# A change to a kernel

A Trainium2 kernel in raw Bass. Each change is traced through the code before it is run; then its result is given, and at the end why.

## The inputs

From the reference program:

~~~python
kernel_name = 'mk_flamingo_gated_d1_seqx_r4_ab3ac4'
~~~

The reference program's inputs, by name, type and shape:

~~~text
x: float32 [4, 512, 512]
ctx_2048: float32 [4, 512, 512]
g_xattn: float32 [1]
g_ffn: float32 [1]
L0_ffn_Wg: float32 [512, 8]
L0_ffn_w1: float32 [8, 512, 2048]
L0_ffn_w2: float32 [8, 2048, 512]
~~~

## The kernel

This version passes the check below. Parts that the changes do not touch are left out, as marked.

~~~python
from contextlib import ExitStack
import concourse.bass as bass
from concourse import mybir
F32 = mybir.dt.float32
F16 = mybir.dt.float16
I32 = mybir.dt.int32
ALU = mybir.AluOpType
ACT = mybir.ActivationFunctionType
X = mybir.AxisListType.X
P = 128
B, T, D = 4, 512, 512
E, F = 8, 2048
S = B * T
C = 640
MT = T // P
NT = S // P
KD = D // P
NF = F // P
NS = C // P
HALF = C // 2
EPS = 1e-5
FP8_MAX = 448.0
ACT_EPS, W_EPS = 1e-4, 1e-6
EXPONENT = 0x7F800000
TOP_MANTISSA = 0x00400000
SNAP = 2.0 ** 20
SNAP_MIN = 1.5 * 2.0 ** 14
W_TOP = 32.0
W_LEAST = 2.0 ** -100
GATE_SCALE = 2.0 ** 14
SKIP = 4096.0
def need(eng, sem, value):
    if not isinstance(value, int) or value > 0:
        eng.wait_ge(sem, value)
def alone(eng, sem):
    eng.sem_inc(sem, 1)
class Chain:
    def __init__(self, eng, sem, base, steps):
        self.eng, self.sem, self.base, self.steps, self.n = eng, sem, base, steps, 0
    def step(self, ins):
        ins.then_inc(self.sem, 1)
        self.n += 1
        self.eng.wait_ge(self.sem, self.base + self.n)
    def end(self):
        assert self.n == self.steps, (self.n, self.steps)
def build(nc, x, ctx_in, g_xattn, g_ffn, wg, w1, w2, out, xsplit):
    with ExitStack() as stack:
        def sb(name, shape, dt):
            return stack.enter_context(nc.sbuf_tensor(name, shape, dt))
        def ps(name, shape, dt):
            return stack.enter_context(nc.psum_tensor(name, shape, dt))
        def sem(name):
            return stack.enter_context(nc.semaphore(name))
# ... lines 54 to 61 left out
        w1_stage = sb("w1_stage", [P, KD, F], F32)
        w2_stage = sb("w2_stage", [P, NF, D], F32)
        w1_split = sb("w1_split", [P, 2, KD, F], F16)
        KB = 256
        region = sb("region", [P, 102 * KB], F32)
        def cut(start_kib, kib, dt=F32):
            piece = region[:, start_kib * KB:(start_kib + kib) * KB]
            return piece if dt == F32 else piece.bitcast(dt)
# ... lines 70 to 75 left out
        xq = cut(32, 8)
        snap = cut(40, 8)
        cq = cut(48, 8)
        xqT = cut(56, 8).rearrange("p (k t) -> p k t", k=KD)
        cqT = cut(64, 8).rearrange("p (k t) -> p k t", k=KD)
# ... lines 81 to 83 left out
        logits, prob, chosen, count_a, count_b, pos = (
            cut(96, 3)[:, j * NT * E:(j + 1) * NT * E].rearrange("p (i e) -> p i e", i=NT) for j in range(6))
        ident32 = cut(99, 1)[:, 0:P]
        ident16 = sb("ident16", [P, P], F16)
        before = sb("before", [P, P], F16)
# ... lines 89 to 93 left out
        tanhs = sb("tanhs", [P, 2], F32)
# ... lines 95 to 100 left out
        rstd = sb("rstd", [P, MT], F32)
# ... lines 102 to 110 left out
        x_deq = sb("x_deq", [P, MT, KD], F32)
        x_up = sb("x_up", [P, MT, KD], F32)
        c_top = sb("c_top", [P, MT * KD], F32)
        c_all = sb("c_all", [P, MT * KD], F32)
        c_deq = sb("c_deq", [P, MT, KD], F32)
        c_up = sb("c_up", [P, MT * KD], F32)
# ... lines 117 to 135 left out
        w_scale = sb("w_scale", [P, 2], F32)
        w_unscale = sb("w_unscale", [P, 2], F32)
        above = cut(32, 4).rearrange("p (i e f) -> p i e f", i=NT, e=E)
        equal = cut(36, 4).rearrange("p (i e f) -> p i e f", i=NT, e=E)
        mm1 = [ps(f"mm1_{i}", [P, 2, 512], F32) for i in range(2)]
        mm2 = [ps(f"mm2_{i}", [P, D], F32) for i in range(2)]
        marks_ps = ps("marks_ps", [P, 512], F32)
        xT_ps = ps("xT_ps", [P, 2 * KD, P], F16)
        turn = [mm1[k // 2][:, k % 2, :] for k in range(KD)]
        prod = mm2
        logit_ps = marks_ps[:, 0:MT * E].rearrange("p (m e) -> p m e", m=MT)
        within_ps = marks_ps[:, 0:NT * E].rearrange("p (i e) -> p i e", i=NT)
        total_ps = mm1[0][:, 0, 0:NT * E].rearrange("p (i e) -> p i e", i=NT)
        found_ps = marks_ps[:, 0:NS * 3].rearrange("p (s c) -> p s c", s=NS)
        names = """x_first x_rest ctx_landed consts_in w1_in0 w1_in1 w1_in2 w1_in3 w2_in0 w2_in1
        w2_in2 w2_in3 rows_out split_out split_free const_base consts tanh_ready
        ln1 var1 std1_ready centred ctop ctop_all xq_ready cq_ready xT_turned cT_turned xqT_ready
        cqT_ready prod_done prod_read ln2 var2 std2_ready norm_scale xn_ready xn_hi split_ready
        xnT_turned xnT_ready logits_done logits_read route exp_in exp_out chosen_ready counts_done
        pool_passed dve_passed picked onehot_ready found_done found_read idx_ready
        peak1_in peak1_out peak2_in peak2_out scale1_ready scale2_ready scaling
        peaked now_ready w1_hi w1_lo w2_hi w2_lo mm1_done hidden_hi hidden_done mm2_done combined
        turned_slots xT_ready""".split()
        q = {n: sem(n) for n in names}
        w1_in = [q[f"w1_in{k}"] for k in range(KD)]
        w2_in = [q[f"w2_in{k}"] for k in range(KD)]
        x_got = [sem(f"x_got{s}") for s in range(NS)]
        acc_got = [sem(f"acc_got{s}") for s in range(NS)]
        rows_back = [sem(f"rows_back{s}") for s in range(NS)]
        LN1_STEPS, LN2_STEPS = 24, 7
        FIND_STEPS, SCALE_STEPS = 3, 3
        WF = NF // KD
        block = stack.enter_context(nc.Block())
        @block.sync
        def _(sp):
            sp.dma_start(x_all[:, 0:MT, :], x_t[:, 0:MT, :]).then_inc(q["x_first"], 16)
            sp.dma_start(cq.rearrange("p (m d) -> p m d", m=MT), ctx_t[0]).then_inc(q["ctx_landed"], 16)
            sp.dma_start(x_all[:, MT:NT, :], x_t[:, MT:NT, :]).then_inc(q["x_rest"], 16)
            def load_w1(e, after):
                for k in range(KD):
                    if after is not None:
                        sp.wait_ge(q["w1_lo"], after + k + 1)
                    sp.dma_start(w1_stage[:, k, :], w1_t[e, :, k, :]).then_inc(w1_in[k], 16)
            def load_w2(e, after):
                for k in range(KD):
                    if after is not None:
                        sp.wait_ge(q["w2_lo"], after + WF * (k + 1))
                    sp.dma_start(w2_stage[:, WF * k:WF * (k + 1), :],
                                 w2_t[e, :, WF * k:WF * (k + 1), :]).then_inc(w2_in[k], 16)
            def store(b):
                sp.wait_ge(q["split_ready"], b + 1)
                sp.dma_start(out_t[b], x_all[:, bass.ds(b * MT, MT), :]).then_inc(q["rows_out"], 16)
                sp.dma_start(xsplit_t[b], xn_split.rearrange("p m h d -> p m (h d)")).then_inc(q["split_out"], 16)
                sp.wait_ge(q["split_out"], 16 * b + 16)
                sp.sem_inc(q["split_free"], 1)
            load_w1(0, None)
            load_w2(0, None)
            sp.sem_inc(q["split_free"], 1)
            with nc.sync.Fori(1, B) as b:
                sp.wait_ge(q["cT_turned"], b * KD)
                sp.dma_start(cq.rearrange("p (m d) -> p m d", m=MT), ctx_t[b]).then_inc(q["ctx_landed"], 16)
                store(b - 1)
            store(B - 1)
            with nc.sync.Fori(0, E - 1) as e:
                load_w1(e + 1, e * KD)
                load_w2(e + 1, e * NF)
        @block.gpsimd
        def _(pool):
# ... lines 204 to 221 left out
            def context_peaks(b):
                pool.wait_ge(q["ctop"], b + 1)
                alone(pool, q["pool_passed"])
                nc.gpsimd.partition_all_reduce(c_all[:, :], c_top[:, :], P,
                                               bass.bass_isa.ReduceOp.max).then_inc(q["ctop_all"], 1)
            context_peaks(0)
            with nc.gpsimd.Fori(1, B) as b:
                context_peaks(b)
            def weight_peak(j, n):
                pool.wait_ge(q[f"peak{j + 1}_in"], n + 1)
                alone(pool, q["pool_passed"])
                nc.gpsimd.partition_all_reduce(peak_all[:, j:j + 1], peak[:, j:j + 1], P,
                                               bass.bass_isa.ReduceOp.max).then_inc(q[f"peak{j + 1}_out"], 1)
            def gather_x(n):
                pool.wait_ge(q["idx_ready"], n + 1)
                alone(pool, q["pool_passed"])
                for s in range(NS):
                    pool.indirect_dma_start(
                        x_slots[:, s, :], None, xsplit,
                        bass.IndirectOffsetOnAxis(ap=row_next[:, s:s + 1], axis=0)).then_inc(x_got[s], 16)
            def gather_acc():
                for s in range(NS):
                    pool.indirect_dma_start(
                        acc[:, s, :], None, out_rows,
                        bass.IndirectOffsetOnAxis(ap=row_next[:, s:s + 1], axis=0)).then_inc(acc_got[s], 16)
            def scatter(e, s):
                pool.wait_ge(q["combined"], e * NS + s + 2)
                alone(pool, q["pool_passed"])
                pool.indirect_dma_start(
                    out_rows, bass.IndirectOffsetOnAxis(ap=back_now[:, s:s + 1], axis=0), acc[:, s, :], None,
                    bounds_check=S - 1, oob_is_err=False).then_inc(rows_back[s], 16)
            weight_peak(0, 0)
            pool.wait_ge(q["rows_out"], 16 * B)
            pool.wait_ge(q["split_out"], 16 * B)
            weight_peak(1, 0)
            gather_x(0)
            gather_acc()
            with nc.gpsimd.Fori(0, E - 1) as e:
                weight_peak(0, e + 1)
                gather_x(e + 1)
                for s in range(NS - 1):
                    scatter(e, s)
                weight_peak(1, e + 1)
                scatter(e, NS - 1)
# ... lines 266 to 270 left out
                scatter(E - 1, s)
            for s in range(NS):
                pool.wait_ge(rows_back[s], 16 * E)
        @block.tensor
        def _(pe):
            def turn_inputs(b):
                pe.wait_ge(q["xq_ready"], b + 1)
                for k in range(KD):
                    for m in range(MT):
                        mm = pe.transpose(turn[k][:, m * P:(m + 1) * P], xq[:, (m * KD + k) * P:(m * KD + k + 1) * P],
                                          ident32[:, :])
                    mm.then_inc(q["xT_turned"], 1)
                pe.wait_ge(q["cq_ready"], b + 1)
                for k in range(KD):
                    pe.wait_ge(q["xqT_ready"], b * KD + k + 1)
                    for m in range(MT):
                        mm = pe.transpose(turn[k][:, m * P:(m + 1) * P], cq[:, (m * KD + k) * P:(m * KD + k + 1) * P],
                                          ident32[:, :])
                    mm.then_inc(q["cT_turned"], 1)
                pe.wait_ge(q["cqT_ready"], b * KD + KD)
            def attend(b):
                for m in range(MT):
                    pe.wait_ge(q["prod_read"], b * MT + m + 1)
                    for k in range(KD):
                        mm = pe.matmul(prod[m % 2][:, :], xqT[:, k, m * P:(m + 1) * P], cqT[:, k, :],
                                       start=(k == 0), stop=(k == KD - 1))
                    mm.then_inc(q["prod_done"], 1)
            def router(b):
                pe.wait_ge(q["xn_ready"], b + 1)
                for k in range(KD):
                    for m in range(MT):
                        mm = pe.transpose(turn[k][:, m * P:(m + 1) * P], xn[:, m, k * P:(k + 1) * P], ident32[:, :])
                    mm.then_inc(q["xnT_turned"], 1)
                pe.wait_ge(q["xnT_ready"], b * KD + KD)
                pe.wait_ge(q["logits_read"], b + 1)
                for m in range(MT):
                    for k in range(KD):
                        mm = pe.matmul(logit_ps[:, m, :], xnT[:, k, m * P:(m + 1) * P], wg_sb[:, k, :],
                                       start=(k == 0), stop=(k == KD - 1))
                mm.then_inc(q["logits_done"], 1)
            pe.wait_ge(q["consts"], 1)
            pe.wait_ge(q["consts_in"], 48)
# ... lines 313 to 323 left out
            def find(n, i):
                if i == 0:
                    pe.wait_ge(q["found_read"], n + 1)
                pe.wait_ge(q["onehot_ready"], n * NT + i + 1)
                for s in range(NS):
                    mm = pe.matmul(found_ps[:, s, :], onehot[:, i % 2, s * P:(s + 1) * P], marks_now[:, i, :],
                                   start=(i == 0 and s == 0), stop=(i == NT - 1), skip_group_check=True)
                mm.then_inc(q["found_done"], 1)
            def turn_slots(n, s):
                pe.wait_ge(x_got[s], 16 * n + 16)
                need(pe, q["xT_ready"], n * NS + s)
                for j in range(2 * KD):
                    mm = pe.transpose(xT_ps[:, j, :], x_slots[:, s, j * P:(j + 1) * P], ident16[:, :])
                mm.then_inc(q["turned_slots"], 1)
            for i in range(NT):
                find(0, i)
            for s in range(NS):
                turn_slots(0, s)
            def expert(e, last):
                pe.wait_ge(q["w1_lo"], e * KD + KD)
                pe.wait_ge(q["xT_ready"], e * NS + NS)
                for f in range(NF):
                    pe.wait_ge(q["hidden_done"], e * NF + f + 1)
                    cols = slice(f * P, (f + 1) * P)
                    for k in range(KD):
                        for wh, xh in ((0, 0), (0, 1), (1, 0)):
                            for c in range(2):
                                mm = pe.matmul(mm1[f % 2][:, c, 0:HALF], w1_split[:, wh, k, cols],
                                               xT[:, xh * KD + k, c * HALF:(c + 1) * HALF],
                                               start=(k == 0 and wh + xh == 0), stop=(k == KD - 1 and wh == 1))
                    mm.then_inc(q["mm1_done"], 1)
                    if not last:
                        find(e + 1, f)
                for s in range(NS):
                    if s != 1:
                        pe.wait_ge(q["combined"], e * NS + max(s, 1))
                    for f in range(NF):
                        if s == 0:
                            pe.wait_ge(q["w2_lo"], e * NF + f + 1)
                            pe.wait_ge(q["hidden_done"], e * NF + f + 3)
                        for hh, wh in ((0, 0), (0, 1), (1, 0)):
                            mm = pe.matmul(mm2[s % 2][:, :], hidden[:, hh, f, s * P:(s + 1) * P], w2_split[:, wh, f, :],
                                           start=(f == 0 and hh + wh == 0), stop=(f == NF - 1 and hh == 1))
                    mm.then_inc(q["mm2_done"], 1)
                    if not last:
                        turn_slots(e + 1, s)
# ... lines 370 to 372 left out
        @block.scalar
        def _(act):
            def x_tile(b, m):
                return x_all[:, bass.ds(b * MT + m, 1), :].rearrange("p o d -> p (o d)")
            act.wait_ge(q["consts_in"], 48)
            nc.scalar.activation(tanhs[:, :], gains[:, :], ACT.Tanh).then_inc(q["tanh_ready"], 1)
            def copy_turned(b, turned, done, dst):
                for k in range(KD):
                    act.wait_ge(turned, b * KD + k + 1)
                    nc.scalar.activation(dst[:, k, :], turn[k], ACT.Copy).then_inc(done, 1)
            def centre(b):
                act.wait_ge(q["var1"], b + 1)
                nc.scalar.activation(std[:, :], var_eps[:, :], ACT.Sqrt).then_inc(q["std1_ready"], 1)
                for m in range(MT):
                    last = nc.scalar.activation(xq[:, m * D:(m + 1) * D], x_tile(b, m), ACT.Identity,
                                                bias=neg_mean[:, m:m + 1])
                last.then_inc(q["centred"], 1)
                copy_turned(b, q["xT_turned"], q["xqT_ready"], xqT)
            def normalise(b):
                act.wait_ge(q["var2"], b + 1)
                nc.scalar.activation(std_b[:, :], var_eps2[:, :], ACT.Sqrt).then_inc(q["std2_ready"], 1)
                act.wait_ge(q["norm_scale"], b + 1)
                act.wait_ge(q["split_free"], b + 1)
                for m in range(MT):
                    last = nc.scalar.activation(xn[:, m, :], x_tile(b, m), ACT.Identity, bias=shift[:, m:m + 1],
                                                scale=rstd_b[:, m:m + 1])
                last.then_inc(q["xn_ready"], 1)
                act.wait_ge(q["xn_ready"], b + 1)
                nc.scalar.activation(xn_split[:, :, 0, :], xn[:, :, :], ACT.Copy).then_inc(q["xn_hi"], 1)
                copy_turned(b, q["xnT_turned"], q["xnT_ready"], xnT)
            centre(0)
            with nc.scalar.Fori(1, B) as b:
                centre(b)
                normalise(b - 1)
            normalise(B - 1)
            act.wait_ge(q["exp_in"], 1)
            nc.scalar.activation(prob[:, :, :], prob[:, :, :], ACT.Exp).then_inc(q["exp_out"], 1)
            def split_w1(n, k):
                act.wait_ge(q["scale1_ready"], n + 1)
                nc.scalar.activation(w1_split[:, 0, k, :], w1_stage[:, k, :], ACT.Copy,
                                     scale=w_scale[:, 0:1]).then_inc(q["w1_hi"], 1)
            def copy_slots(n, s):
                act.wait_ge(q["turned_slots"], n * NS + s + 1)
                nc.scalar.activation(xT[:, :, s * P:(s + 1) * P], xT_ps[:, :, :], ACT.Copy).then_inc(q["xT_ready"], 1)
            for k in range(KD):
                split_w1(0, k)
            for s in range(NS):
                copy_slots(0, s)
            def expert(e, last):
                for f in range(NF):
                    act.wait_ge(q["mm1_done"], e * NF + f + 1)
                    nc.scalar.activation(hidden[:, 0, f, :].rearrange("p (c h) -> p c h", c=2),
                                         mm1[f % 2][:, :, 0:HALF], ACT.Relu).then_inc(q["hidden_hi"], 1)
                    if f == 0:
                        act.wait_ge(q["scale2_ready"], e + 1)
                    nc.scalar.activation(w2_split[:, 0, f, :], w2_stage[:, f, :], ACT.Copy,
                                         scale=w_scale[:, 1:2]).then_inc(q["w2_hi"], 1)
                if not last:
                    for s in range(NS):
                        if s < KD:
                            split_w1(e + 1, s)
                        copy_slots(e + 1, s)
            with nc.scalar.Fori(0, E - 1) as e:
                expert(e, False)
            expert(E - 1, True)
        @block.vector
        def _(dve):
            V = nc.vector
            dve.sem_inc(q["prod_read"], 2)
            dve.sem_inc(q["logits_read"], 1)
            dve.sem_inc(q["hidden_done"], 2)
            dve.sem_inc(q["combined"], 1)
            dve.sem_inc(q["found_read"], 1)
            def x_tile(b, m):
                return x_all[:, bass.ds(b * MT + m, 1), :].rearrange("p o d -> p (o d)")
            def over(ap, n):
                return ap.unsqueeze(len(ap.shape)).broadcast_to(list(ap.shape) + [n])
            def blocks(ap):
                return ap.rearrange("p (j d) -> p j d", d=P)
            def round_fp8(ch, data, done=None):
                ch.step(V.tensor_scalar(snap.bitcast(I32), data.bitcast(I32), EXPONENT, TOP_MANTISSA,
                                        ALU.bitwise_and, ALU.bitwise_or))
                ch.step(V.tensor_scalar(snap, snap, SNAP, SNAP_MIN, ALU.mult, ALU.max))
                ch.step(V.tensor_tensor(data, data, snap, ALU.add))
                last = V.tensor_tensor(data, data, snap, ALU.subtract)
                if done is None:
                    ch.step(last)
                else:
                    last.then_inc(done, 1)
            def refine(ch, var, start, work, result):
                ch.step(V.reciprocal(work, start))
                ch.step(V.tensor_tensor(work, var, work, ALU.mult))
                ch.step(V.tensor_tensor(work, start, work, ALU.add))
                ch.step(V.reciprocal(work, work))
                ch.step(V.tensor_scalar(result, work, 2.0, None, ALU.mult))
            def quantise(b, landed):
                ch = Chain(dve, q["ln1"], b * LN1_STEPS, LN1_STEPS)
                dve.wait_ge(landed, 16)
                for m in range(MT):
                    last = V.bn_stats(bn[:, m, :], x_tile(b, m))
                ch.step(last)
                alone(dve, q["dve_passed"])
                for m in range(MT):
                    last = V.bn_aggr(mv[:, m, :], bn[:, m, :])
                ch.step(last)
                V.tensor_scalar(neg_mean[:, :], mv[:, :, 0], -1.0, None, ALU.mult)
                V.tensor_scalar(var_eps[:, :], mv[:, :, 1], EPS, None, ALU.add).then_inc(q["var1"], 1)
                dve.wait_ge(q["ctx_landed"], 16 * b + 16)
                V.tensor_reduce(c_top[:, :], blocks(cq), X, ALU.max, apply_absolute_value=True).then_inc(q["ctop"], 1)
                dve.wait_ge(q["std1_ready"], b + 1)
                refine(ch, var_eps[:, :], std[:, :], std2[:, :], rstd[:, :])
                dve.wait_ge(q["centred"], b + 1)
                top = x_top[:, :, :]
                ch.step(V.tensor_reduce(top.rearrange("p m k -> p (m k)"), blocks(xq), X, ALU.max,
                                        apply_absolute_value=True))
                ch.step(V.tensor_tensor(top, top, over(rstd[:, :], KD), ALU.mult))
                ch.step(V.tensor_scalar(x_safe[:, :, :], top, ACT_EPS, None, ALU.max))
                V.tensor_scalar(x_deq[:, :, :], x_safe[:, :, :], 1.0 / FP8_MAX, None, ALU.mult)
                ch.step(V.reciprocal(x_up[:, :, :], x_safe[:, :, :]))
                ch.step(V.scalar_tensor_tensor(x_up[:, :, :], x_up[:, :, :], FP8_MAX, over(rstd[:, :], KD),
                                               ALU.mult, ALU.mult))
                ch.step(V.tensor_tensor(blocks(xq), blocks(xq), over(x_up[:, :, :].rearrange("p m k -> p (m k)"), P),
                                        ALU.mult))
                round_fp8(ch, xq)
                V.tensor_tensor(blocks(xq), blocks(xq), over(x_deq[:, :, :].rearrange("p m k -> p (m k)"), P),
                                ALU.mult).then_inc(q["xq_ready"], 1)
                dve.wait_ge(q["ctop_all"], b + 1)
                ch.step(V.tensor_scalar(c_all[:, :], c_all[:, :], W_EPS, None, ALU.max))
                V.tensor_scalar(c_deq[:, :, :].rearrange("p m k -> p (m k)"), c_all[:, :], 1.0 / FP8_MAX, None, ALU.mult)
                ch.step(V.reciprocal(c_up[:, :], c_all[:, :]))
                ch.step(V.tensor_scalar(c_up[:, :], c_up[:, :], FP8_MAX, None, ALU.mult))
                ch.step(V.tensor_tensor(blocks(cq), blocks(cq), over(c_up[:, :], P), ALU.mult))
                round_fp8(ch, cq, q["cq_ready"])
                ch.end()
            def scale_context(b):
                for k in range(KD):
                    dve.wait_ge(q["cT_turned"], b * KD + k + 1)
                    V.tensor_tensor(blocks(cqT[:, k, :]), blocks(turn[k]), over(c_deq[:, :, k], P),
                                    ALU.mult).then_inc(q["cqT_ready"], 1)
            def residual(b):
                ch = Chain(dve, q["ln2"], b * LN2_STEPS, LN2_STEPS)
                for m in range(MT):
                    dve.wait_ge(q["prod_done"], b * MT + m + 1)
                    V.scalar_tensor_tensor(x_tile(b, m), prod[m % 2][:, :], tanhs[:, 0:1], x_tile(b, m),
                                           ALU.mult, ALU.add).then_inc(q["prod_read"], 1)
                dve.wait_ge(q["prod_read"], b * MT + MT + 2)
                alone(dve, q["dve_passed"])
                for m in range(MT):
                    last = V.bn_stats(bn2[:, m, :], x_tile(b, m))
                ch.step(last)
                alone(dve, q["dve_passed"])
                for m in range(MT):
                    last = V.bn_aggr(mv2[:, m, :], bn2[:, m, :])
                ch.step(last)
                V.tensor_scalar(var_eps2[:, :], mv2[:, :, 1], EPS, None, ALU.add).then_inc(q["var2"], 1)
                dve.wait_ge(q["std2_ready"], b + 1)
                refine(ch, var_eps2[:, :], std_b[:, :], std2_b[:, :], rstd_b[:, :])
                V.scalar_tensor_tensor(shift[:, :], mv2[:, :, 0], -1.0, rstd_b[:, :], ALU.mult,
                                       ALU.mult).then_inc(q["norm_scale"], 1)
                ch.end()
            def finish(b):
                dve.wait_ge(q["xn_hi"], b + 1)
                V.tensor_tensor(xn_split[:, :, 1, :], xn[:, :, :], xn_split[:, :, 0, :],
                                ALU.subtract).then_inc(q["split_ready"], 1)
                dve.wait_ge(q["logits_done"], b + 1)
                V.tensor_copy(logits[:, bass.ds(b * MT, MT), :], logit_ps).then_inc(q["logits_read"], 1)
            quantise(0, q["x_first"])
            scale_context(0)
            dve.wait_ge(q["tanh_ready"], 1)
            with nc.vector.Fori(1, B) as b:
                quantise(b, q["x_rest"])
                residual(b - 1)
                scale_context(b)
                finish(b - 1)
            residual(B - 1)
            finish(B - 1)
            dve.wait_ge(q["logits_read"], B + 1)
            def w_peak(ch, n, j):
                parts = (top1, top2)[j]
                V.tensor_reduce(peak[:, j:j + 1], parts[:, :], X, ALU.max).then_inc(q[f"peak{j + 1}_in"], 1)
            def w_scales(n, j, steps):
                ch = Chain(dve, q["scaling"], steps, SCALE_STEPS)
                dve.wait_ge(q[f"peak{j + 1}_out"], n + 1)
                u = unit[:, j:j + 1]
                ch.step(V.tensor_scalar(u, peak_all[:, j:j + 1], W_LEAST, None, ALU.max))
                ch.step(V.tensor_scalar(u.bitcast(I32), u.bitcast(I32), EXPONENT, None, ALU.bitwise_and))
                V.tensor_scalar(w_unscale[:, j:j + 1], u, 1.0 / W_TOP, None, ALU.mult)
                ch.step(V.reciprocal(w_scale[:, j:j + 1], u))
                V.tensor_scalar(w_scale[:, j:j + 1], w_scale[:, j:j + 1], W_TOP, None,
                                ALU.mult).then_inc(q[f"scale{j + 1}_ready"], 1)
                ch.end()
            def peak_w1(n, i):
                if i % (NF // KD) == 0:
                    dve.wait_ge(w1_in[i // (NF // KD)], 16 * n + 16)
                part = w1_stage[:, i // (NF // KD), :].rearrange("p (j f) -> p j f", j=NF // KD)[:, i % (NF // KD), :]
                return V.tensor_reduce(top1[:, i:i + 1], part, X, ALU.max, apply_absolute_value=True)
            def peak_w2(n, k):
                dve.wait_ge(w2_in[k], 16 * n + 16)
                return V.tensor_reduce(top2[:, k:k + 1], w2_stage[:, WF * k:WF * (k + 1), :].rearrange(
                    "p f d -> p (f d)"), X, ALU.max, apply_absolute_value=True)
            def low_w1(n, k):
                dve.wait_ge(q["w1_hi"], n * KD + k + 1)
                V.scalar_tensor_tensor(w1_split[:, 1, k, :], w1_stage[:, k, :], w_scale[:, 0:1], w1_split[:, 0, k, :],
                                       ALU.mult, ALU.subtract).then_inc(q["w1_lo"], 1)
            for i in range(NF):
                last = peak_w1(0, i)
            last.then_inc(q["picked"], 1)
            dve.wait_ge(q["picked"], 1)
            w_peak(None, 0, 0)
            for k in range(KD):
                last = peak_w2(0, k)
            last.then_inc(q["picked"], 1)
            dve.wait_ge(q["picked"], 2)
            w_peak(None, 0, 1)
            ch = Chain(dve, q["route"], 0, None)
            ch.step(V.tensor_reduce(row_a[:, :], logits[:, :, :], X, ALU.max))
            V.tensor_tensor(prob[:, :, :], logits[:, :, :], over(row_a[:, :], E), ALU.subtract).then_inc(q["exp_in"], 1)
            mine = over(logits[:, :, :], E)
            other = logits[:, :, :].unsqueeze(2).broadcast_to([P, NT, E, E])
            ch.step(V.tensor_tensor(above, other, mine, ALU.is_gt))
# ... lines 593 to 621 left out
            ch.step(V.tensor_tensor(marks[:, :, :, 2].rearrange("p e i -> p i e"), prob[:, :, :], high, ALU.subtract))
            def pick(n, steps):
                V.tensor_copy(slot_now[:, :], slots[:, bass.ds(n, 1), :].rearrange("p o i -> p (o i)"))
                V.tensor_copy(marks_now[:, :, :].rearrange("p i c -> p (i c)"),
                              marks[:, bass.ds(n, 1), :, :].rearrange("p o i c -> p (o i c)")).then_inc(q["picked"], 1)
                dve.wait_ge(q["picked"], steps)
            def onehot_tile(n, i, free):
                if free is not None:
                    dve.wait_ge(q["found_done"], free)
                V.tensor_scalar(onehot[:, i % 2, :], slot_iota[:, :], slot_now[:, i:i + 1], None,
                                ALU.is_equal).then_inc(q["onehot_ready"], 1)
            def read_list(n):
                ch = Chain(dve, q["ln1"], B * LN1_STEPS + n * FIND_STEPS, FIND_STEPS)
                dve.wait_ge(q["found_done"], n * NT + NT)
                V.tensor_copy(found[:, :, :], found_ps).then_inc(q["found_read"], 1)
                dve.wait_ge(q["found_read"], n + 2)
                V.tensor_scalar(empty[:, :], found[:, :, 0], 0.0, SKIP, ALU.is_equal, ALU.mult)
                ch.step(V.tensor_scalar(row_next[:, :], found[:, :, 0], -1.0, 0.0, ALU.add, ALU.max))
                ch.step(V.tensor_tensor(gate_next[:, :], found[:, :, 1], found[:, :, 2], ALU.add))
                V.scalar_tensor_tensor(back_next[:, :], found[:, :, 0], -1.0, empty[:, :], ALU.add, ALU.add)
                ch.step(V.tensor_scalar(gate_next[:, :], gate_next[:, :], tanhs[:, 1:2], None, ALU.mult))
                V.tensor_scalar(gate_next[:, :], gate_next[:, :], 1.0 / GATE_SCALE, None,
                                ALU.mult).then_inc(q["idx_ready"], 1)
                ch.end()
            pick(0, 3)
            for i in range(NT):
                onehot_tile(0, i, i - 1 if i >= 2 else None)
            w_scales(0, 0, 0)
            w_scales(0, 1, SCALE_STEPS)
            read_list(0)
            for k in range(KD):
                low_w1(0, k)
            def expert(e, last):
                n = e + 1
                if not last:
                    pick(n, e + 4)
                for f in range(NF):
                    if not last:
                        onehot_tile(n, f, n * NT + f - 1)
                    dve.wait_ge(q["hidden_hi"], e * NF + f + 1)
                    V.scalar_tensor_tensor(hidden[:, 1, f, :].rearrange("p (c h) -> p c h", c=2),
                                           mm1[f % 2][:, :, 0:HALF], 0.0,
                                           hidden[:, 0, f, :].rearrange("p (c h) -> p c h", c=2),
                                           ALU.max, ALU.subtract).then_inc(q["hidden_done"], 1)
                    dve.wait_ge(q["w2_hi"], e * NF + f + 1)
                    V.scalar_tensor_tensor(w2_split[:, 1, f, :], w2_stage[:, f, :], w_scale[:, 1:2],
                                           w2_split[:, 0, f, :], ALU.mult, ALU.subtract).then_inc(q["w2_lo"], 1)
                    if not last:
                        ins = peak_w1(n, f)
                        if f == NF - 1:
                            ins.then_inc(q["peaked"], 1)
                            dve.wait_ge(q["peaked"], e * 2 + 1)
                            w_peak(None, n, 0)
                for s in range(NS):
                    dve.wait_ge(acc_got[s], 16 * e + 16)
                V.tensor_scalar(gate_now[:, :], gate_next[:, :], w_unscale[:, 0:1], w_unscale[:, 1:2],
                                ALU.mult, ALU.mult)
                V.tensor_copy(back_now[:, :], back_next[:, :]).then_inc(q["now_ready"], 1)
                dve.wait_ge(q["now_ready"], e + 1)
                if not last:
                    read_list(n)
                    w_scales(n, 0, (e + 1) * 2 * SCALE_STEPS)
                for s in range(NS):
                    if not last:
                        if s < KD:
                            low_w1(n, s)
                        if s > 0:
                            ins = peak_w2(n, s - 1)
                        if s == NS - 1:
                            ins.then_inc(q["peaked"], 1)
                            dve.wait_ge(q["peaked"], e * 2 + 2)
                            w_peak(None, n, 1)
                    dve.wait_ge(q["mm2_done"], e * NS + s + 1)
                    V.scalar_tensor_tensor(acc[:, s, :], mm2[s % 2][:, :], gate_now[:, s:s + 1], acc[:, s, :],
                                           ALU.mult, ALU.add).then_inc(q["combined"], 1)
                if not last:
                    w_scales(n, 1, (e + 1) * 2 * SCALE_STEPS + SCALE_STEPS)
            with nc.vector.Fori(0, E - 1) as e:
                expert(e, False)
            expert(E - 1, True)
_INS = ["x", "ctx_2048", "g_xattn", "g_ffn", "L0_ffn_Wg", "L0_ffn_w1", "L0_ffn_w2"]
def kernel(**inputs):
# ... lines 704 to 708 left out
    for name in _INS:
        a = np.ascontiguousarray(inputs[name])
        arrays["in_" + name] = a
        args.append(nc.dram_tensor("in_" + name, a.shape, mybir.dt.from_np(a.dtype), kind="ExternalInput").ap())
    args.append(nc.dram_tensor("out_0", (B, T, D), F32, kind="ExternalOutput").ap())
    args.append(nc.dram_tensor("x_split", (S, 2 * D), F16, kind="Internal").ap())
# ... lines 715 to 717 left out
~~~

## The check

Each version is built for the chip and then run in the instruction-level simulator with its race detector on. The run must end, and the outputs must be finite and agree with the reference within bounds. A version can fail by a data race, a semaphore race, a deadlock, NaN or inf, wrong values, a read of memory that it has not written, or a refusal by the build. The simulator fills memory that was never written with NaN and refuses most reads of bytes that still belong to an earlier tile.

## Change 1, to the kernel above

~~~diff
--- before.py
+++ after.py
@@ -142,14 +142,14 @@
         marks_ps = ps("marks_ps", [P, 512], F32)
         xT_ps = ps("xT_ps", [P, 2 * KD, P], F16)
         turn = [mm1[k // 2][:, k % 2, :] for k in range(KD)]
-        prod = mm2
+        prod = [mm2[0][:, :], mm2[1][:, :], xT_ps[:, :, :].rearrange("p j t -> p (j t)").bitcast(F32), marks_ps[:, :]]
         logit_ps = marks_ps[:, 0:MT * E].rearrange("p (m e) -> p m e", m=MT)
         within_ps = marks_ps[:, 0:NT * E].rearrange("p (i e) -> p i e", i=NT)
         total_ps = mm1[0][:, 0, 0:NT * E].rearrange("p (i e) -> p i e", i=NT)
         found_ps = marks_ps[:, 0:NS * 3].rearrange("p (s c) -> p s c", s=NS)
         names = """x_first x_rest ctx_landed consts_in w1_in0 w1_in1 w1_in2 w1_in3 w2_in0 w2_in1
         w2_in2 w2_in3 rows_out split_out split_free const_base consts tanh_ready
-        ln1 var1 std1_ready centred ctop ctop_all xq_ready cq_ready xT_turned cT_turned xqT_ready
+        x_up_ready x_upped c_up_ready c_upped x_rounded ln1 var1 std1_ready centred ctop ctop_all xq_ready cq_ready xT_turned cT_turned xqT_ready
         cqT_ready prod_done prod_read ln2 var2 std2_ready norm_scale xn_ready xn_hi split_ready
         xnT_turned xnT_ready logits_done logits_read route exp_in exp_out chosen_ready counts_done
         pool_passed dve_passed picked onehot_ready found_done found_read idx_ready
@@ -162,7 +162,7 @@
         x_got = [sem(f"x_got{s}") for s in range(NS)]
         acc_got = [sem(f"acc_got{s}") for s in range(NS)]
         rows_back = [sem(f"rows_back{s}") for s in range(NS)]
-        LN1_STEPS, LN2_STEPS = 24, 7
+        LN1_STEPS, LN2_STEPS = 19, 7
         FIND_STEPS, SCALE_STEPS = 3, 3
         WF = NF // KD
         block = stack.enter_context(nc.Block())
@@ -253,9 +253,9 @@
             weight_peak(0, 0)
             pool.wait_ge(q["rows_out"], 16 * B)
             pool.wait_ge(q["split_out"], 16 * B)
-            weight_peak(1, 0)
             gather_x(0)
             gather_acc()
+            weight_peak(1, 0)
             with nc.gpsimd.Fori(0, E - 1) as e:
                 weight_peak(0, e + 1)
                 gather_x(e + 1)
@@ -274,25 +274,26 @@
         @block.tensor
         def _(pe):
             def turn_inputs(b):
+                pe.wait_ge(q["cq_ready"], b + 1)
+                for k in range(KD):
+                    for m in range(MT):
+                        mm = pe.transpose(turn[k][:, m * P:(m + 1) * P], cq[:, (m * KD + k) * P:(m * KD + k + 1) * P],
+                                          ident32[:, :])
+                    mm.then_inc(q["cT_turned"], 1)
                 pe.wait_ge(q["xq_ready"], b + 1)
                 for k in range(KD):
+                    pe.wait_ge(q["cqT_ready"], b * KD + k + 1)
                     for m in range(MT):
                         mm = pe.transpose(turn[k][:, m * P:(m + 1) * P], xq[:, (m * KD + k) * P:(m * KD + k + 1) * P],
                                           ident32[:, :])
                     mm.then_inc(q["xT_turned"], 1)
-                pe.wait_ge(q["cq_ready"], b + 1)
-                for k in range(KD):
-                    pe.wait_ge(q["xqT_ready"], b * KD + k + 1)
-                    for m in range(MT):
-                        mm = pe.transpose(turn[k][:, m * P:(m + 1) * P], cq[:, (m * KD + k) * P:(m * KD + k + 1) * P],
-                                          ident32[:, :])
-                    mm.then_inc(q["cT_turned"], 1)
-                pe.wait_ge(q["cqT_ready"], b * KD + KD)
+                pe.wait_ge(q["xqT_ready"], b * KD + KD)
             def attend(b):
                 for m in range(MT):
-                    pe.wait_ge(q["prod_read"], b * MT + m + 1)
+                    if m == MT - 1:
+                        need(pe, q["logits_read"], b)
                     for k in range(KD):
-                        mm = pe.matmul(prod[m % 2][:, :], xqT[:, k, m * P:(m + 1) * P], cqT[:, k, :],
+                        mm = pe.matmul(prod[m], xqT[:, k, m * P:(m + 1) * P], cqT[:, k, :],
                                        start=(k == 0), stop=(k == KD - 1))
                     mm.then_inc(q["prod_done"], 1)
             def router(b):
@@ -302,7 +303,6 @@
                         mm = pe.transpose(turn[k][:, m * P:(m + 1) * P], xn[:, m, k * P:(k + 1) * P], ident32[:, :])
                     mm.then_inc(q["xnT_turned"], 1)
                 pe.wait_ge(q["xnT_ready"], b * KD + KD)
-                pe.wait_ge(q["logits_read"], b + 1)
                 for m in range(MT):
                     for k in range(KD):
                         mm = pe.matmul(logit_ps[:, m, :], xnT[:, k, m * P:(m + 1) * P], wg_sb[:, k, :],
@@ -376,6 +376,10 @@
                 return x_all[:, bass.ds(b * MT + m, 1), :].rearrange("p o d -> p (o d)")
             act.wait_ge(q["consts_in"], 48)
             nc.scalar.activation(tanhs[:, :], gains[:, :], ACT.Tanh).then_inc(q["tanh_ready"], 1)
+            def split_w1(n, k):
+                act.wait_ge(q["scale1_ready"], n + 1)
+                nc.scalar.activation(w1_split[:, 0, k, :], w1_stage[:, k, :], ACT.Copy,
+                                     scale=w_scale[:, 0:1]).then_inc(q["w1_hi"], 1)
             def copy_turned(b, turned, done, dst):
                 for k in range(KD):
                     act.wait_ge(turned, b * KD + k + 1)
@@ -387,7 +391,6 @@
                     last = nc.scalar.activation(xq[:, m * D:(m + 1) * D], x_tile(b, m), ACT.Identity,
                                                 bias=neg_mean[:, m:m + 1])
                 last.then_inc(q["centred"], 1)
-                copy_turned(b, q["xT_turned"], q["xqT_ready"], xqT)
             def normalise(b):
                 act.wait_ge(q["var2"], b + 1)
                 nc.scalar.activation(std_b[:, :], var_eps2[:, :], ACT.Sqrt).then_inc(q["std2_ready"], 1)
@@ -400,22 +403,47 @@
                 act.wait_ge(q["xn_ready"], b + 1)
                 nc.scalar.activation(xn_split[:, :, 0, :], xn[:, :, :], ACT.Copy).then_inc(q["xn_hi"], 1)
                 copy_turned(b, q["xnT_turned"], q["xnT_ready"], xnT)
+                act.wait_ge(q["logits_done"], b + 1)
+                nc.scalar.activation(logits[:, bass.ds(b * MT, MT), :], logit_ps, ACT.Copy).then_inc(q["logits_read"], 1)
+            def up(b):
+                act.wait_ge(q["x_up_ready"], b + 1)
+                for j in range(MT * KD):
+                    last = nc.scalar.activation(xq[:, j * P:(j + 1) * P], xq[:, j * P:(j + 1) * P], ACT.Copy,
+                                                scale=x_up[:, j // KD, j % KD:j % KD + 1])
+                last.then_inc(q["x_upped"], 1)
+            def context_up(b):
+                act.wait_ge(q["c_up_ready"], b + 1)
+                for j in range(MT * KD):
+                    last = nc.scalar.activation(cq[:, j * P:(j + 1) * P], cq[:, j * P:(j + 1) * P], ACT.Copy,
+                                                scale=c_up[:, j:j + 1])
+                last.then_inc(q["c_upped"], 1)
+            def down(b):
+                act.wait_ge(q["x_rounded"], b + 1)
+                for j in range(MT * KD):
+                    last = nc.scalar.activation(xq[:, j * P:(j + 1) * P], xq[:, j * P:(j + 1) * P], ACT.Copy,
+                                                scale=x_deq[:, j // KD, j % KD:j % KD + 1])
+                last.then_inc(q["xq_ready"], 1)
+                copy_turned(b, q["xT_turned"], q["xqT_ready"], xqT)
             centre(0)
+            context_up(0)
+            up(0)
+            down(0)
             with nc.scalar.Fori(1, B) as b:
                 centre(b)
+                context_up(b)
+                up(b)
+                down(b)
                 normalise(b - 1)
+            for k in range(2):
+                split_w1(0, k)
             normalise(B - 1)
+            for k in range(2, KD):
+                split_w1(0, k)
             act.wait_ge(q["exp_in"], 1)
             nc.scalar.activation(prob[:, :, :], prob[:, :, :], ACT.Exp).then_inc(q["exp_out"], 1)
-            def split_w1(n, k):
-                act.wait_ge(q["scale1_ready"], n + 1)
-                nc.scalar.activation(w1_split[:, 0, k, :], w1_stage[:, k, :], ACT.Copy,
-                                     scale=w_scale[:, 0:1]).then_inc(q["w1_hi"], 1)
             def copy_slots(n, s):
                 act.wait_ge(q["turned_slots"], n * NS + s + 1)
                 nc.scalar.activation(xT[:, :, s * P:(s + 1) * P], xT_ps[:, :, :], ACT.Copy).then_inc(q["xT_ready"], 1)
-            for k in range(KD):
-                split_w1(0, k)
             for s in range(NS):
                 copy_slots(0, s)
             def expert(e, last):
@@ -438,8 +466,6 @@
         @block.vector
         def _(dve):
             V = nc.vector
-            dve.sem_inc(q["prod_read"], 2)
-            dve.sem_inc(q["logits_read"], 1)
             dve.sem_inc(q["hidden_done"], 2)
             dve.sem_inc(q["combined"], 1)
             dve.sem_inc(q["found_read"], 1)
@@ -481,6 +507,11 @@
                 V.tensor_reduce(c_top[:, :], blocks(cq), X, ALU.max, apply_absolute_value=True).then_inc(q["ctop"], 1)
                 dve.wait_ge(q["std1_ready"], b + 1)
                 refine(ch, var_eps[:, :], std[:, :], std2[:, :], rstd[:, :])
+                dve.wait_ge(q["ctop_all"], b + 1)
+                ch.step(V.tensor_scalar(c_all[:, :], c_all[:, :], W_EPS, None, ALU.max))
+                V.tensor_scalar(c_deq[:, :, :].rearrange("p m k -> p (m k)"), c_all[:, :], 1.0 / FP8_MAX, None, ALU.mult)
+                ch.step(V.reciprocal(c_up[:, :], c_all[:, :]))
+                V.tensor_scalar(c_up[:, :], c_up[:, :], FP8_MAX, None, ALU.mult).then_inc(q["c_up_ready"], 1)
                 dve.wait_ge(q["centred"], b + 1)
                 top = x_top[:, :, :]
                 ch.step(V.tensor_reduce(top.rearrange("p m k -> p (m k)"), blocks(xq), X, ALU.max,
@@ -489,20 +520,13 @@
                 ch.step(V.tensor_scalar(x_safe[:, :, :], top, ACT_EPS, None, ALU.max))
                 V.tensor_scalar(x_deq[:, :, :], x_safe[:, :, :], 1.0 / FP8_MAX, None, ALU.mult)
                 ch.step(V.reciprocal(x_up[:, :, :], x_safe[:, :, :]))
-                ch.step(V.scalar_tensor_tensor(x_up[:, :, :], x_up[:, :, :], FP8_MAX, over(rstd[:, :], KD),
-                                               ALU.mult, ALU.mult))
-                ch.step(V.tensor_tensor(blocks(xq), blocks(xq), over(x_up[:, :, :].rearrange("p m k -> p (m k)"), P),
-                                        ALU.mult))
-                round_fp8(ch, xq)
-                V.tensor_tensor(blocks(xq), blocks(xq), over(x_deq[:, :, :].rearrange("p m k -> p (m k)"), P),
-                                ALU.mult).then_inc(q["xq_ready"], 1)
-                dve.wait_ge(q["ctop_all"], b + 1)
-                ch.step(V.tensor_scalar(c_all[:, :], c_all[:, :], W_EPS, None, ALU.max))
-                V.tensor_scalar(c_deq[:, :, :].rearrange("p m k -> p (m k)"), c_all[:, :], 1.0 / FP8_MAX, None, ALU.mult)
-                ch.step(V.reciprocal(c_up[:, :], c_all[:, :]))
-                ch.step(V.tensor_scalar(c_up[:, :], c_up[:, :], FP8_MAX, None, ALU.mult))
-                ch.step(V.tensor_tensor(blocks(cq), blocks(cq), over(c_up[:, :], P), ALU.mult))
+                V.scalar_tensor_tensor(x_up[:, :, :], x_up[:, :, :], FP8_MAX, over(rstd[:, :], KD),
+                                       ALU.mult, ALU.mult).then_inc(q["x_up_ready"], 1)
+                dve.wait_ge(q["c_upped"], b + 1)
                 round_fp8(ch, cq, q["cq_ready"])
+                dve.wait_ge(q["cq_ready"], b + 1)
+                dve.wait_ge(q["x_upped"], b + 1)
+                round_fp8(ch, xq, q["x_rounded"])
                 ch.end()
             def scale_context(b):
                 for k in range(KD):
@@ -513,9 +537,9 @@
                 ch = Chain(dve, q["ln2"], b * LN2_STEPS, LN2_STEPS)
                 for m in range(MT):
                     dve.wait_ge(q["prod_done"], b * MT + m + 1)
-                    V.scalar_tensor_tensor(x_tile(b, m), prod[m % 2][:, :], tanhs[:, 0:1], x_tile(b, m),
+                    V.scalar_tensor_tensor(x_tile(b, m), prod[m], tanhs[:, 0:1], x_tile(b, m),
                                            ALU.mult, ALU.add).then_inc(q["prod_read"], 1)
-                dve.wait_ge(q["prod_read"], b * MT + MT + 2)
+                dve.wait_ge(q["prod_read"], b * MT + MT)
                 alone(dve, q["dve_passed"])
                 for m in range(MT):
                     last = V.bn_stats(bn2[:, m, :], x_tile(b, m))
@@ -534,20 +558,7 @@
                 dve.wait_ge(q["xn_hi"], b + 1)
                 V.tensor_tensor(xn_split[:, :, 1, :], xn[:, :, :], xn_split[:, :, 0, :],
                                 ALU.subtract).then_inc(q["split_ready"], 1)
-                dve.wait_ge(q["logits_done"], b + 1)
-                V.tensor_copy(logits[:, bass.ds(b * MT, MT), :], logit_ps).then_inc(q["logits_read"], 1)
-            quantise(0, q["x_first"])
-            scale_context(0)
-            dve.wait_ge(q["tanh_ready"], 1)
-            with nc.vector.Fori(1, B) as b:
-                quantise(b, q["x_rest"])
-                residual(b - 1)
-                scale_context(b)
-                finish(b - 1)
-            residual(B - 1)
-            finish(B - 1)
-            dve.wait_ge(q["logits_read"], B + 1)
-            def w_peak(ch, n, j):
+            def w_peak(n, j):
                 parts = (top1, top2)[j]
                 V.tensor_reduce(peak[:, j:j + 1], parts[:, :], X, ALU.max).then_inc(q[f"peak{j + 1}_in"], 1)
             def w_scales(n, j, steps):
@@ -574,16 +585,27 @@
                 dve.wait_ge(q["w1_hi"], n * KD + k + 1)
                 V.scalar_tensor_tensor(w1_split[:, 1, k, :], w1_stage[:, k, :], w_scale[:, 0:1], w1_split[:, 0, k, :],
                                        ALU.mult, ALU.subtract).then_inc(q["w1_lo"], 1)
+            quantise(0, q["x_first"])
+            scale_context(0)
+            dve.wait_ge(q["tanh_ready"], 1)
+            with nc.vector.Fori(1, B) as b:
+                quantise(b, q["x_rest"])
+                scale_context(b)
+                residual(b - 1)
+                finish(b - 1)
             for i in range(NF):
                 last = peak_w1(0, i)
             last.then_inc(q["picked"], 1)
             dve.wait_ge(q["picked"], 1)
-            w_peak(None, 0, 0)
-            for k in range(KD):
-                last = peak_w2(0, k)
-            last.then_inc(q["picked"], 1)
-            dve.wait_ge(q["picked"], 2)
-            w_peak(None, 0, 1)
+            w_peak(0, 0)
+            residual(B - 1)
+            w_scales(0, 0, 0)
+            for k in range(2):
+                low_w1(0, k)
+            finish(B - 1)
+            for k in range(2, KD):
+                low_w1(0, k)
+            dve.wait_ge(q["logits_read"], B)
             ch = Chain(dve, q["route"], 0, None)
             ch.step(V.tensor_reduce(row_a[:, :], logits[:, :, :], X, ALU.max))
             V.tensor_tensor(prob[:, :, :], logits[:, :, :], over(row_a[:, :], E), ALU.subtract).then_inc(q["exp_in"], 1)
@@ -643,14 +665,16 @@
                 V.tensor_scalar(gate_next[:, :], gate_next[:, :], 1.0 / GATE_SCALE, None,
                                 ALU.mult).then_inc(q["idx_ready"], 1)
                 ch.end()
-            pick(0, 3)
+            pick(0, 2)
             for i in range(NT):
                 onehot_tile(0, i, i - 1 if i >= 2 else None)
-            w_scales(0, 0, 0)
-            w_scales(0, 1, SCALE_STEPS)
             read_list(0)
             for k in range(KD):
-                low_w1(0, k)
+                last = peak_w2(0, k)
+            last.then_inc(q["picked"], 1)
+            dve.wait_ge(q["picked"], 3)
+            w_peak(0, 1)
+            w_scales(0, 1, SCALE_STEPS)
             def expert(e, last):
                 n = e + 1
                 if not last:
@@ -671,7 +695,7 @@
                         if f == NF - 1:
                             ins.then_inc(q["peaked"], 1)
                             dve.wait_ge(q["peaked"], e * 2 + 1)
-                            w_peak(None, n, 0)
+                            w_peak(n, 0)
                 for s in range(NS):
                     dve.wait_ge(acc_got[s], 16 * e + 16)
                 V.tensor_scalar(gate_now[:, :], gate_next[:, :], w_unscale[:, 0:1], w_unscale[:, 1:2],
@@ -690,7 +714,7 @@
                         if s == NS - 1:
                             ins.then_inc(q["peaked"], 1)
                             dve.wait_ge(q["peaked"], e * 2 + 2)
-                            w_peak(None, n, 1)
+                            w_peak(n, 1)
                     dve.wait_ge(q["mm2_done"], e * NS + s + 1)
                     V.scalar_tensor_tensor(acc[:, s, :], mm2[s % 2][:, :], gate_now[:, s:s + 1], acc[:, s, :],
                                            ALU.mult, ALU.add).then_inc(q["combined"], 1)
~~~

### Trace

1. The diff, in order.
   - `prod` grows from two banks (`mm2`) to four: `mm2[0]`, `mm2[1]`, `xT_ps` as F32, and `marks_ps`.
   - New semaphores: `x_up_ready`, `x_upped`, `c_up_ready`, `c_upped`, `x_rounded`. `LN1_STEPS` goes 24 to 19.
   - Pool: `weight_peak(1, 0)` moves behind `gather_x(0)` and `gather_acc()`.
   - PE: `turn_inputs` turns `cq` first, then `xq`. `attend` drops the `prod_read` wait and adds `need(pe, q["logits_read"], b)` at m = 3. `router` drops `logits_read`.
   - ACT: `split_w1` is defined earlier; `copy_turned` for `xqT` moves to `down`; the logits copy moves here; `up`, `context_up` and `down` are new; `split_w1(0, 0..1)` stands before `normalise(B - 1)`, and k = 2, 3 after it.
   - DVE: the initial increments of `prod_read` and `logits_read` go. `quantise` is reordered. `residual` waits `b * MT + MT`. `scale_context(b)` precedes `residual(b - 1)`. Peak, scale and low-part work for w1 moves around `residual(B - 1)` and `finish(B - 1)`. The w2 peak moves behind `read_list(0)`; `pick(0, 2)` replaces `pick(0, 3)`.

2. Step count of `quantise`: bn_stats and bn_aggr make 2, `refine` 5 (7), the `c_all` max and reciprocal (9), the reduce, `top` multiply, `x_safe` and `x_up` reciprocal (13), `round_fp8(ch, cq, ...)` 3 (16), `round_fp8(ch, xq, ...)` 3 (19). This equals 19, and `read_list` uses the constant for its base, so both agree.

3. Are the new PSUM views sound? `xT_ps` is 8 x 128 F16 = 2048 bytes, so 512 F32, one bank. `marks_ps` is 512 F32, one bank. Each of the four m has its own bank, so one group's start flag clears no other open group.

4. Can `attend(b)` overwrite an unread product? The PE call sequence (lines 313 to 323) is left out; `xqT` being reused suggests attend, turn_inputs, router. In `router(b)` the PE waits `xn_ready >= b + 1`. ACT sends that after `var2 >= b + 1`, which DVE sends after `prod_read >= b * MT + MT`. With b = 0 that is 4, the four reads of block 0. A router of b followed by an attend of b + 1 therefore has all four banks read. The same wait lets `logit_ps` reuse `marks_ps`.

5. Logits bank: `attend(b)` at m = 3 waits `logits_read >= b`. For b = 0 it passes, for b = 2 it needs two copies, for b = 3 three. ACT copies after `logits_done`. Nothing is overwritten unread. The final DVE wait `logits_read >= B` is 4, matching the removed preload.

6. `xq` and `cq` handling. DVE signals `c_up_ready`, ACT scales `cq` and signals `c_upped`, DVE rounds it and signals `cq_ready`, then waits `x_upped` before rounding `xq`. `snap` is shared by the two roundings; `dve.wait_ge(q["cq_ready"], b + 1)` covers the last subtract of the first. Are `x_deq` values overwritten while `down(b - 1)` reads them? DVE rewrites `x_deq` after `centred >= b + 1`, and `centre(b)` follows `down(b - 1)` on ACT's queue, which the Trainium skill's PSUM page calls strict FIFO. `copy_turned` in between also waits on PE work that needs `xq_ready`. That closes it. The [P, 1] slices of `x_up`, `c_up` and `x_deq` are legal scale operands in SBUF.

7. Loop progress for b = 1. ACT runs `centre(1)`, `context_up(1)`, `up(1)`, then `down(1)` waits `x_rounded >= 2` and the turned `xq`. PE turns `cq` first, DVE's `scale_context(1)` feeds `cqT_ready`, and PE turns `xq`. DVE needs nothing of `normalise(0)` until `residual(0)`, which follows `scale_context(1)`. ACT reaches `normalise(0)` after `down(1)`. No cycle. b = 2 and 3 run the same way.

8. After the loop, does the moved w1 work advance? ACT has done `normalise(0)`, `normalise(1)` and `normalise(2)`, so `std2_ready` is 3. Its next lines are `for k in range(2): split_w1(0, k)`, whose first line is `act.wait_ge(q["scale1_ready"], n + 1)`, a wait for 1. `normalise(B - 1)` stands behind it.

9. Who raises `scale1_ready` to 1? Only `w_scales(0, 0, 0)` on DVE, with `.then_inc(q[f"scale{j + 1}_ready"], 1)`. DVE's order after its loop is 16 `peak_w1`, `picked` at 1, `w_peak(0, 0)`, `residual(B - 1)`, `w_scales(0, 0, 0)`. Is the call reachable? Within `residual(3)`, the products come from PE: `prod_done` 13 to 16. PE needs no ACT work past `down(3)` for these, and `logits_read >= 3` is met by `normalise(2)`. DVE then sends `var2` = 4 and meets `dve.wait_ge(q["std2_ready"], b + 1)`, a wait for 4.

10. Who raises `std2_ready` from 3 to 4? The only sender is the Sqrt in `normalise(b)`: `nc.scalar.activation(std_b[:, :], var_eps2[:, :], ACT.Sqrt).then_inc(q["std2_ready"], 1)`, and for b = 3 that is `normalise(B - 1)`, behind `split_w1(0, 0)` in ACT's stream. So ACT holds at `scale1_ready >= 1` with the value 0, and DVE holds at `std2_ready >= 4` with the value 3. Does another route break the ring? Pool's `weight_peak(0, 0)` only delivers `peak1_out`, which DVE would wait on inside `w_scales`, after `residual(3)`. No preload of either semaphore is printed. The ring stays closed.

11. Remaining places. `picked` counts: 1 after `peak_w1`, 2 in `pick(0, 2)`, 3 after `peak_w2`, and `pick(1, 4)` in the first expert, consistent. `scaling` bases: 0 and then 3, in order. Pool's `gather_x(0)` needs `idx_ready` from `read_list(0)`, which stands before `w_peak(0, 1)`, so the new Pool order fits. SP's last `store(3)` would wait `split_ready >= 4` for ever, a consequence of the ring.

12. Weighing. The epilogue ring between ACT and DVE depends on no timing: each engine's stream is in order and each awaited increment sits behind the other's wait. Nothing printed before it shows a race; the reused PSUM banks close through `xn_ready` and `logits_read`. The forecast is a hang after the fourth block's products are added, with ACT on `scale1_ready` and DVE on `std2_ready`.

Verdict before the run: it deadlocks (chance of passing: 2 in 100).

### Result

The version deadlocked.

~~~text
DeadlockException: Deadlock detected!
simulate(): machine quiescent with 55 timeline(s) still parked — deadlock:
  core 0 I-107: parked on SemWait { wait: SyncWait { sync_type: semaphore, id: 143, ant_name: Some("split_ready"), wait_mode: sem_ge_imm, wait_value: Some(4), wait_reg: None }, receive_overhead_ns: 0 }
  core 0 I-217: parked on SemWait { wait: SyncWait { sync_type: semaphore, id: 112, ant_name: Some("rows_out"), wait_mode: sem_ge_imm, wait_value: Some(64), wait_reg: None }, receive_overhead_ns: 8 }
  core 0 I-2591: parked on SemWait { wait: SyncWait { sync_type: semaphore, id: 164, ant_name: Some("scale1_ready"), wait_mode: sem_ge_imm, wait_value: Some(1), wait_reg: None }, receive_overhead_ns: 8 }
  core 0 I-3169: parked on SemWait { wait: SyncWait { sync_type: semaphore, id: 139, ant_name: Some("std2_ready"), wait_mode: sem_ge_imm, wait_value: Some(4), wait_reg: None }, receive_overhead_ns: 7 }
[cut]
~~~

## Trying a fix

Step 10 found this ring. I-2591 is ACT's `scale1_ready` wait for 1 and I-3169 DVE's `std2_ready` wait for 4; I-107 (`split_ready`, 4) and I-217 (`rows_out`, 64) follow from them. The message is cut. Raising `scale1_ready` before `residual(B - 1)` keeps the early splits.

~~~diff
--- before.py
+++ after.py
@@ -599,6 +599,6 @@
             dve.wait_ge(q["picked"], 1)
             w_peak(0, 0)
+            w_scales(0, 0, 0)
             residual(B - 1)
-            w_scales(0, 0, 0)
             for k in range(2):
                 low_w1(0, k)
~~~

`w_scales(0, 0, 0)` needs only `peak1_out` at 1, which Pool sends after `peak1_in`, already raised by `w_peak(0, 0)`. ACT then makes two splits and reaches the fourth Sqrt, so `residual(B - 1)` can end. `low_w1` for k = 0 and 1 finds `w1_hi` at 2 before `finish(B - 1)`. The `scaling` and `ln2` counts are separate and unchanged. The main risk is a second fault in the later code or the left-out PE order that the hang hid; this seems modest. Chance of passing: 87 in 100.

The patched version passed the check.

The run confirms that moving the call cures the ring and that the later code passes the check; the patched version was not run on a chip. All of the change stays, but VectorE now waits for Pool's `peak1_out` before it adds the fourth block's products, so that overlap is given up. Another place is ScalarE's stream: both early splits could go behind `normalise(B - 1)`, at the price of their early place.

## Why change 1 failed

The rule comes from the code: each engine takes its waits in its own stream order, so an increment placed behind a wait cannot help to meet that wait. In the original kernel every `split_w1(0, k)` followed `normalise(B - 1)`, which protected these lines. A chip would hang too: an unsatisfiable set of semaphore waits is a cause of hangs that the Trainium skill's debugging page names.

The trace in hindsight. The forecast of a deadlock was right. Steps 8 to 10 decided it. One remark in step 9 is false if read alone: that PE needs no ACT work past `down(3)`. `attend(3)` at m = 3 waits `logits_read` for 3, which `normalise(2)` sends after `down(3)`, as the same sentence goes on to say. It does no harm, since `normalise(2)` stands before `split_w1(0, 0)` in ACT's stream. Step 4 rested on the left-out tensor call order, a guess the ring does not need. The patched version differs from the failing one only by the moved call, and its pass supports steps 2 to 7 and the counts and Pool order of step 11 in the simulator.

To carry over. When a wait or an increment is added or moved between engines' streams, list for each wait it touches the increment that meets it and every wait ahead of that increment in its own stream. Do the same for each wait so listed, and check that no chain leads back to the wait it began with.
